# A change to a kernel

A Trainium2 kernel in Tile. Each change is traced through the code before it is run; then its result is given, and at the end why.

## The inputs

From the reference program:

~~~python
kernel_name = 'mk_prb_d2_jaxref_r8_3d2618'
~~~

The reference program's inputs, by name, type and shape:

~~~text
L0_attn_x: float32 [16, 512, 128]
L0_attn_wq_w: float32 [128, 128]
L0_attn_wk_w: float32 [128, 128]
L0_attn_wv_w: float32 [128, 128]
L0_attn_q_norm_w: float32 [128]
L0_attn_k_norm_w: float32 [128]
L0_attn_alpha_w: float32 [1, 8192]
L0_attn_theta_w: float32 [1, 8192]
L0_attn_eta_w: float32 [1, 8192]
L0_attn_mem_w0: float32 [256, 128]
L0_attn_mem_w1: float32 [128, 256]
L0_attn_mem_ln_w: float32 [128]
L0_ffn_conv_w: float32 [128, 128, 3]
L0_ffn_conv_b: float32 [128]
L0_ffn_wqkv: float32 [384, 128]
L0_ffn_bqkv: float32 [384]
L0_ffn_wo: float32 [128, 128]
L0_ffn_bo: float32 [128]
L0_ffn_ln1_g: float32 [128]
L0_ffn_ln1_b: float32 [128]
L0_ffn_gate_w: float32 [128, 8]
L0_ffn_gate_b: float32 [8]
L0_ffn_w1: float32 [8, 128, 512]
L0_ffn_b1: float32 [8, 512]
L0_ffn_w2: float32 [8, 512, 128]
L0_ffn_b2: float32 [8, 128]
L0_ffn_ln2_g: float32 [128]
L0_ffn_ln2_b: float32 [128]
L1_attn_Wqkv_w: float32 [384, 128]
L1_attn_Wqkv_b: float32 [384]
L1_attn_conv_w: float32 [128, 128, 3]
L1_attn_conv_b: float32 [128]
L1_attn_out_w: float32 [128, 128]
L1_attn_out_b: float32 [128]
L1_ffn_gate_weight: float32 [32, 128]
L1_ffn_gate_up_proj: float32 [32, 192, 128]
L1_ffn_down_proj: float32 [32, 128, 96]
~~~

## The kernel

This version passes the check below. Parts that the changes do not touch are left out, as marked.

~~~python
from contextlib import ExitStack
import numpy as np
import concourse.bass as bass
import concourse.tile as tile
from concourse import mybir
from concourse._compat import with_exitstack
F32 = mybir.dt.float32
I32 = mybir.dt.int32
FR = mybir.dt.float32r
BF = mybir.dt.bfloat16
AF = mybir.ActivationFunctionType
ALU = mybir.AluOpType
AX = mybir.AxisListType
P = 128
B, S, D = 16, 512, 128
N = B * S
TB = S // P
CHUNK = 64
NC = S // CHUNK
INTER = 256
HEADS, DH = 16, 8
NG = 4
NT8, NH = 8, 4
EXP0, DFF = 8, 512
EXP1, FF1, TOPK = 32, 96, 8
NTILE = N // P
BASE_LR = 0.01
TURN = 2750
ARRAY = 860
SCALE = 1.0 / float(np.sqrt(DH))
BIG = 3.0e38
XW = D + EXP1
ROWSA = ["qn", "kn", "mln"]
ROWS0 = ["g1", "b1n", "bv0", "bo0"]
ROWSB = ["g2", "b2n", "bv1", "bo1"]
COLS = {"cb0": 0, "bq0": 1, "bk0": 2, "bq1": 3, "bk1": 4, "cb1": 5, "iota": 6, "fb": 7}
NCOLS = 7 + EXP0 * 4
CONST = {"ident": 128, "ones": 128}
CONST0 = {"selp": 128, "mjc": 64, "mc": 8, "w3": 192}
CONST1 = {"tri": 128, "caus": 512, "eoff": 32}
PA = {"wq": 128, "wk": 128, "wv": 128, "mem": 512, "w1T": 256}
PB = {"cw": 384, "wq": 128, "wk": 128, "wv": 128, "wo": 128}
PD = {"wq": 128, "wk": 128, "wv": 128, "cw": 384, "wo": 128, "gw": 32}
def offsets(table):
    out, at = {}, 0
    for name, width in table.items():
        out[name] = (at, at + width)
        at += width
    return out, at
class Pack:
    def __init__(self, t, table):
        self.t, (self.at, _) = t, offsets(table)
    def __call__(self, name):
        lo, hi = self.at[name]
        return self.t[:, lo:hi]
def bc(ap, axis, n):
    u = ap.unsqueeze(axis)
    shape = list(u.shape)
    shape[axis] = n
    return u.to_broadcast(shape)
@with_exitstack
def network(ctx: ExitStack, tc: tile.TileContext, a, out):
    nc = tc.nc
    PSUM = bass.MemoryType.PSUM
    const = ctx.enter_context(tc.tile_pool(name="const", bufs=1))
    dram = ctx.enter_context(tc.tile_pool(name="dram", bufs=1, space=bass.MemoryType.DRAM))
    sm = ctx.enter_context(tc.tile_pool(name="sm", bufs=4))
    acc = dram.tile([N + P, D], F32, name="acc")
    ao = dram.tile([B, P, TB, D], F32, name="ao")
    x1d = dram.tile([2, B, P, S], F32, name="x1d")
    xw = dram.tile([N, XW], F32, name="xw")
    xt = dram.tile([2, B, P, S], F32, name="xt")
    ctab = dram.tile([EXP1 * NTILE, P], F32, name="ctab")
    zrow = dram.tile([2, NH, S], F32, name="zrow")
    rowd = {
        n: [dram.tile([NT8, 2, 32, S], F32, name=f"{n}{i}") for i in range(3)]
        for n in ("rq0", "rk0", "rq1", "rk1", "r2")
    }
    topd = [dram.tile([TB * 16, P], F32, name=f"top{i}") for i in range(4)]
# ... lines 80 to 84 left out
    def load(pool, name, shape):
        t = pool.tile(shape, F32, bufs=1, name="sb_" + name)
        nc.sync.dma_start(t, a[name])
        return t
    def load_rows(pool, name, names):
        t = pool.tile([P, len(names) * D], F32, bufs=1, name="sb_" + name)
        nc.sync.dma_start(t, a[name].partition_broadcast(P))
        return {n: t[:, i * D : (i + 1) * D] for i, n in enumerate(names)}
    C = Pack(load(const, "const", [P, sum(CONST.values())]), CONST)
# ... lines 94 to 97 left out
    gates0 = [const.tile([P, P], F32, name=f"pr{i}") for i in range(2)]
    for t in gates0:
        nc.gpsimd.memset(t, 0.0)
    nhalf = const.tile([P, 8], F32, name="nhalf")
    nc.gpsimd.memset(nhalf, -0.5)
    phalf = const.tile([P, 1], F32, name="phalf")
    nc.gpsimd.memset(phalf, 0.5)
    totT = const.tile([EXP1, NTILE], F32, name="totT")
    row = load_rows(const, "rowsC", ["gb"])
    def col(name, i=0):
        k = COLS[name] + i
        return cols[:, k : k + 1]
    pools, done, locks, clock, newest, cleared, held, read, cell = {}, {}, set(), [0], [None], [None], [0], [0], []
    lent = set()
    def mark(*m):
        done[m] = clock[0]
    def after(*marks, lag=0):
        while not all(m in done and clock[0] >= done[m] + lag for m in marks):
            yield
    def acquire(name):
        while name in locks:
            yield
        locks.add(name)
    def take(free, got):
        while not free:
            yield
        got.append(free.pop(0))
    def room():
        while held[0] >= pools["work"]:
            yield
    def hold(name):
        held[0] += 1
        return work(name)
    def drop():
        read[0] += 1
    def work(name):
        return pools["ps"].tile([P, 512], F32, tag="bank", bufs=5, name=name)
    def toks(ap):
        return ap.rearrange("p (t d) -> p t d", d=P)
    def flat(ap):
        return ap.rearrange("p t d -> p (t d)")
    load_ns, look_ns, array_ns, at_ffn = [0.0], [0.0], [0.0], [-9]
    def mm(o, lhsT, rhs, start=True, stop=True):
        n = int(np.prod(rhs.shape[1:]))
        if lhsT.dtype == FR:
            load_ns[0] += 0.5 * (0.45 * n + 105)
        else:
            t = 0.42 * n if lhsT.shape[-1] == 32 and n >= P else 2 * max(0.834 * n, 110)
            load_ns[0] += t
            array_ns[0] += t
        nc.tensor.matmul(o, lhsT=lhsT, rhs=rhs, start=start, stop=stop)
    def fill():
        n = int((ARRAY - array_ns[0]) / 1.67) // P * P
        if clock[0] - at_ffn[0] > 2 and n > 0 and held[0] < pools["work"]:
            o = work("fill")
            nc.tensor.matmul(o[:, 0:n], lhsT=ident, rhs=cell[0][:, 0:n], start=True, stop=True)
        array_ns[0] = 0.0
    def rsqrt(dst, src, scale, eps, n):
        t = sm.tile([P, n], F32, tag="rs_t", name="rs_t")
        nc.gpsimd.tensor_scalar(t, src, scale, eps, ALU.mult, ALU.add)
        nc.gpsimd.tensor_tensor(dst, t, nhalf[:, :n], ALU.pow)
    def moments(src, out):
        st = sm.tile([P, TB, 6], F32, tag="ln_st", name="ln_st")
        mv = sm.tile([P, TB, 2], F32, tag="ln_mv", name="ln_mv")
        rs = sm.tile([P, TB], F32, tag="ln_rs", name="ln_rs")
        for t in range(TB):
            nc.vector.bn_stats(st[:, t, :], src[:, t, :])
            nc.vector.bn_aggr(mv[:, t, :], st[:, t, :])
            if t == 1:
                yield
        rsqrt(rs, mv[:, :, 1], 1.0, 1e-5, TB)
        out.append((mv, rs))
        yield
    def layernorm(dst, src, gain=None, shift=None, on=None):
# ... lines 172 to 174 left out
        for t in range(TB):
# ... lines 176 to 178 left out
            if t % 2 == 1:
                yield
        if gain is not None:
            nc.gpsimd.tensor_tensor(dst, dst, bc(gain, 1, TB), ALU.mult)
            yield
            nc.gpsimd.tensor_tensor(dst, dst, bc(shift, 1, TB), ALU.add)
            yield
    def turn4(src, name="tp"):
        tp = work(name)
        for t in range(4):
            nc.tensor.transpose(tp[:, t * P : (t + 1) * P], src(t), ident)
        load_ns[0] += 600
        array_ns[0] += 600
        return tp
    def transpose_tokens(dst, src):
        nc.scalar.copy(dst, turn4(lambda t: src[:, t, :]))
    def rms_rows(dst, y, n, pool):
        ss = sm.tile([P, n], F32, tag="ss", name="ss")
        for t in range(n):
            sq = pool.tile([P, D], F32, tag="junk", name="sq")
            nc.scalar.activation(sq, y[:, t, :], AF.Square, accum_out=ss[:, t : t + 1])
        rsqrt(dst, ss, 1.0 / D, 1e-6, n)
    def ends(stage, name):
        yield from stage
        mark(*name)
    def idle(n):
        for _ in range(n):
            yield
    class Turns:
        def __init__(self, stages):
            self.stages, self.live, self.turn = stages, [], 0
        def run(self, until=None):
            while (self.stages or self.live) and (until is None or not until()):
                self.live += [x[1:] for x in self.stages if x[0] <= self.turn]
                self.stages = [x for x in self.stages if x[0] > self.turn]
                self.live.sort(key=lambda x: x[0])
                newest[0] = cleared[0] = None
                step = lambda x: next(x[1], StopIteration) is not StopIteration
                left = [x for x in self.live if x[0] == 0 and step(x)]
                with ExitStack() as behind:
                    if newest[0] is not None:
                        behind.enter_context(tc.issue_after(newest[0].ins))
                    left += [x for x in self.live if x[0] == 1 and step(x)]
                    if cleared[0] is not None:
                        behind.enter_context(tc.issue_after(cleared[0].ins))
                    left += [x for x in self.live if x[0] > 1 and step(x)]
                self.live = left
                self.turn += 1
                fill()
                held[0] -= read[0]
                read[0] = 0
                load_ns[0] = look_ns[0] = 0.0
                locks.discard("values")
                clock[0] = self.turn
    def padded_values(pool, i):
        vp = pool.tile([P, TB, HEADS, 32], F32, bufs=1, name=f"vp{i}")
        return ready_values(vp)
    def ready_values(vp):
        nc.gpsimd.memset(vp, 0.0)
        for j in range(2):
            nc.gpsimd.memset(
                vp.rearrange("p t (b j) x -> p (t b) j x", j=2)[:, :, j, 16 * j + DH : 16 * j + DH + 1], 1.0
            )
        free_values.append(vp)
        yield
    def split_rows(p, bias, order, dst):
        yield from acquire("split")
        hi = att.tile([P, S], FR, tag="hi", bufs=1, name="hi")
        lo = att.tile([P, S], FR, tag="lo", bufs=1, name="lo")
# ... lines 248 to 251 left out
        at = dst.rearrange("t r (d j) s -> j (t r d) s", j=4)
# ... lines 253 to 256 left out
    def project_values(w, bias, src, vp):
# ... lines 258 to 265 left out
        for j in range(2):
            nc.vector.tensor_tensor(
                v[:, :, :, j, 16 * j : 16 * j + DH], src[:, :, :, j, :], bc(b8[:, :, j, :], 1, TB), ALU.add
            )
        drop()
        yield
    def widths(causal):
        for i in range(TB):
            n = S if not causal else S - i * P
            per = {S: 1, 3 * P: 1, 2 * P: 2, P: 4}[n]
            for t in range(0, NH, per):
                yield i, n, per, t
    def rows_in(slot, c, src_q, src_k):
        q, kx, _ = slot
        for r in range(2):
            for dst, src in ((q, src_q), (kx, src_k)):
                nc.sync.dma_start(
                    dst[64 * r : 64 * r + 32, :, :].bitcast(F32),
                    src[NH * c : NH * c + NH, r].rearrange("t x s -> x t s"),
                )
            nc.sync.dma_start(q[64 * r + 32 : 64 * r + 34, :, :].bitcast(F32), zrow)
    def largest(slot, causal):
        q, k, at = slot
        yield from acquire("p1")
        nm = att.tile([P, TB, 2, NH], F32, tag="nm", bufs=2, name="nm")
        for i, n, per, t in widths(causal):
            qt = TB - 1 - i
            look_ns[0] = {S: 2050, 3 * P: 1800, 2 * P: 2450, P: 3000}[n] if causal else 1750
            sv = [work("s1")[:, 0 : per * n].rearrange("p (i n) -> p i n", i=per) for r in range(2)]
            for u in range(per):
                for r in range(2):
                    rr = slice(64 * r, 64 * r + 64)
                    mm(sv[r][:, u, :], q[rr, t + u, qt * P : (qt + 1) * P], k[rr, t + u, :n])
            for r in range(2):
                if causal and per == 1:
                    newest[0] = nc.vector.tensor_tensor_reduce(
                        out=sv[r][:, 0, :], in0=sv[r][:, 0, :], in1=row["caus"][:, S - n :], scale=1.0, scalar=-BIG,
# ... lines 303 to 305 left out
                if causal:
                    dg = sv[r][:, :, n - P : n]
                    nc.vector.tensor_tensor(dg, dg, bc(row["caus"][:, S - P :], 1, per), ALU.add)
                newest[0] = nc.vector.tensor_reduce(nm[:, qt, r, t : t + per], sv[r], AX.X, ALU.max)
            yield
        locks.remove("p1")
        padded = maxima.pop(0)
        maxima.append(padded)
        mp = padded[:, 0 : TB * 16].rearrange("p (t r i x) -> p t r i x", t=TB, r=2, i=2)
        nc.vector.tensor_scalar(mp[:, :, :, 0, :].bitcast(FR), nm, -1.0, None, ALU.mult)
# ... lines 316 to 319 left out
        yield from room()
        tp = work("tpm")
        nc.tensor.transpose(tp[:, 0:P], padded, ident)
        m = att.tile([TB * 16, P], FR, tag="m", bufs=1, name="m")
        nc.scalar.copy(m, tp[0 : TB * 16, 0:P])
        nc.sync.dma_start(at, m.bitcast(F32))
        at = at.rearrange("(a r i t) s -> r i t a s", r=2, i=2, t=NH)
        for r in range(2):
            rows = q[64 * r + 32 : 64 * r + 34, :, :].bitcast(F32)
            nc.sync.dma_start(rows.rearrange("i t (a s) -> i t a s", s=P), at[r])
        yield
    def weighted(slot, vp, c, causal, cn, name):
        q, k, _ = slot
        yield from acquire("p2")
        cnv = cn.rearrange("p t (a c j d) -> p (t a) c j d", c=2, j=2, d=DH)
        old, last = [], []
        got = []
        def values(heads):
            for head in heads:
                kt, n, t, r, e = head
                lent.discard(id(head))
                g = 2 * (t % 2) + r
                j = t // 2
                mm(
                    got[0][32 * g : 32 * g + 32, S - n :], vp[:, kt, 4 * g + 2 * c + j, :], e,
                    start=(kt == 0 and j == 0), stop=(kt == TB - 1 and j == 1),
                )
            if kt == TB - 1 and t == NH - 1:
                cs = att.tile([P, S], F32, tag="cs", bufs=1, name="cs")
                nc.scalar.copy(cs, got[0])
                locks.remove("ctx")
                last.append(cs)
        def tail(least):
            if not got and "ctx" not in locks:
                locks.add("ctx")
                got.append(pools["ps"].tile([P, 512], F32, tag="ctx", bufs=1, name="pc"))
            if got and len(old) >= least:
                locks.add("values")
                for _ in range(min(len(old) // 4, 2)):
                    values([old.pop(0) for _ in range(4)])
        for i, (kt, n, per, t) in enumerate(widths(causal)):
            while len(old) >= pools["heads"] and not got and "ctx" in locks:
                yield
            s = pools["ps"].tile([P, 2, 512], F32, tag="p2", bufs=pools["p2"], name="s2")
            sv = s[:, :, 0 : per * n].rearrange("p r (i n) -> p r i n", i=per)
            for u in range(per):
                for r in range(2):
                    rr = slice(64 * r, 64 * r + 64)
                    mm(sv[:, r, u, :], k[rr, t + u, kt * P : (kt + 1) * P], q[rr, t + u, S - n :])
            tail(pools["heads"])
            pool = pools["weights"][i % len(pools["weights"])]
            e = pool.tile([P, 2, 512], F32, tag="e", bufs=3, name="e")
            nc.scalar.activation(e[:, :, 0 : per * n], s[:, :, 0 : per * n], AF.Exp, scale=SCALE)
            ev = e[:, :, 0 : per * n].rearrange("p r (i n) -> p r i n", i=per)
            if causal:
                for r in range(2):
                    cleared[0] = nc.gpsimd.affine_select(
                        out=ev[:, r, :, 0:P], in_=ev[:, r, :, 0:P], pattern=[[0, per], [1, P]],
                        compare_op=ALU.is_ge, fill=0.0, base=0, channel_multiplier=-1,
                    )
            for u in range(per):
                for r in range(2):
                    old.append((kt, n, t + u, r, ev[:, r, u, :]))
                    if pool is pools["mid"]:
                        lent.add(id(old[-1]))
            yield
        locks.remove("p2")
        free_slots.append(slot)
        turns.stages.append((turns.turn, 2, ends(summed(old, tail, last, c, cnv), name)))
    def summed(old, tail, last, c, cnv):
        while old:
            tail(4)
            yield
        cs, = last
        yield from room()
        held[0] += 1
        tp = turn4(lambda t: cs[:, t * P : (t + 1) * P], "tpc")
        yield
        tv = tp.rearrange("p (b j x) -> p b j x", j=2, x=16)
        rec = sm.tile([P, TB * NG, 2], F32, tag="rec", name="rec")
        nc.vector.reciprocal(rec, tv[:, :, :, DH])
        nc.vector.tensor_tensor(cnv[:, :, c], tv[:, :, :, 0:DH], bc(rec, 3, DH), ALU.mult)
        drop()
        yield
    def conv(o, w, src):
        mm(o, w(1), src, stop=False)
        mm(o[:, 1:S], w(0), src[:, 0 : S - 1], start=False, stop=False)
        mm(o[:, 0 : S - 1], w(2), src[:, 1:S], start=False)
    credit, fetched = [0.0], {}
    def fetch1(w1, w2, e):
        w1[e] = ff.tile([P, DFF], F32, tag="ew1", bufs=2, name="ew1")
        nc.sync.dma_start(w1[e], a["ew1"][:, e, :])
    def fetch2(w1, w2, e):
        w2[e] = ff.tile([P, 4, D], F32, tag="ew2", bufs=2, name="ew2")
        nc.sync.dma_start(w2[e], a["ew2"][:, e])
    def fetch0(b):
        x1T = ff.tile([P, S], F32, tag="x1T", bufs=1, name="x1T")
        nc.sync.dma_start(x1T, x1d[1, b])
        fetched[b] = x1T, {}, {}
        fetch1(*fetched[b][1:], 0)
        fetch2(*fetched[b][1:], 0)
    def ffn(b):
        yield from after(("x1", b))
        ac = ff.tile([P, TB, D], F32, tag="x1", bufs=1, name="ac")
# ... lines 424 to 430 left out
        prT = ff.tile([P, P], F32, tag="y", bufs=2, name="prT")
        def gate():
# ... lines 433 to 437 left out
            mx = sm.tile([P, TB], F32, tag="mx", name="mx")
            nc.vector.tensor_tensor(pr, pgt, bc(row["gb"][:, 0:EXP0], 1, TB), ALU.add)
            drop()
            nc.vector.tensor_reduce(mx, pr, AX.X, ALU.max)
            nc.vector.tensor_tensor(pr, pr, bc(mx, 2, EXP0), ALU.subtract)
            yield
            nc.scalar.activation(pr, pr, AF.Exp)
            yield
            sp = sm.tile([P, TB], F32, tag="sp", name="sp")
            nc.vector.tensor_reduce(sp, pr, AX.X, ALU.add)
            nc.vector.reciprocal(sp, sp)
            nc.vector.tensor_tensor(pr, pr, bc(sp, 2, EXP0), ALU.mult)
            yield
            yield from room()
            ptp = work("ptp")
            nc.tensor.transpose(ptp[:, 0:P], padded, ident)
            nc.scalar.copy(prT, ptp[:, 0:P])
            yield from idle(2)
            yield from room()
            pb2 = work("pb2")
            mm(pb2, prT, eb2)
            y = ff.tile([P, TB, D], F32, tag="y", bufs=2, name="y")
# ... lines 460 to 463 left out
        def first(i):
            e, f = divmod(i, 4)
            if e + 1 < EXP0 and f < 2:
                (fetch1, fetch2)[f](w1, w2, e + 1)
            ph = work("phe")
            mm(ph, w1[e][:, f * P : (f + 1) * P], x1T)
            hs[i] = ff.tile([P, S], F32, tag="hTe", bufs=3, name="hTe")
            nc.scalar.activation(hs[i], ph, AF.Relu, bias=col("fb", i))
            if i == n - 1 and ("x1", b + 1) in done:
                fetch0(b + 1)
        def second(i):
# ... lines 475 to 478 left out
            for t in range(TB):
                nc.tensor.matmul(
                    pye[0][:, t, :], lhsT=h[:, t * P : (t + 1) * P], rhs=w2[e][:, f, :],
                    start=(f == 0 and t == 0), stop=(f == 3), skip_group_check=True,
                )
            if f == 3:
                y = ff.tile([P, TB, D], F32, tag="y", bufs=2, name="y")
# ... lines 486 to 490 left out
        for i in range(1, n):
            units += [(first, i), (second, i - 1)]
        units.append((second, n - 1))
        gating, at = gate(), 0
        while at < len(units):
            at_ffn[0] = clock[0]
            credit[0] = min(credit[0] + TURN - load_ns[0], 4000)
            more = int(max(credit[0] + 500, 0) // 1000)
            if pools["pairs"]:
                more = more // 2 * 2 if "values" not in locks or more > 3 else 0
            if credit[0] > -2000:
                more = max(more, int((look_ns[0] - load_ns[0] - 400) / 1000 + 0.7))
            for fn, u in units[at : at + more]:
                if held[0] >= pools["work"] - (fn is second and u % 4 == 0):
                    break
                fn(u)
                at += 1
                credit[0] -= 1000
            next(gating, None)
            yield
        yield
        nc.sync.dma_start(x1d[0, b], flat(ac))
        mark("ffn", b)
        yield
    ORDERED = {mybir.EngineType.PE}
    NT = B // 2
    main = ExitStack()
    att = main.enter_context(tc.tile_pool(name="att", bufs=1))
    early = main.enter_context(ExitStack())
    fa = early.enter_context(tc.tile_pool(name="fa", bufs=2, side="right"))
    ff = main.enter_context(tc.tile_pool(name="ff", bufs=1))
    ps = main.enter_context(tc.tile_pool(name="psum", bufs=1, space=PSUM))
    pools.update(ps=ps, p2=1, work=3, weights=[att], mid=None, heads=4, pairs=True)
    Wt = Pack(load(fa, "pb", [P, sum(PB.values())]), PB)
    cell.append(Wt.t)
    row.update(load_rows(fa, "rows0", ROWS0))
    free_slots, free_values = [], []
    def score_slot(pool, i, on):
        q = pool.tile([P, NH, S], FR, bufs=1, name=f"qx{i}")
        k = pool.tile([P, NH, S], FR, bufs=1, name=f"kx{i}")
        return ready_slot((q, k, topd[i]), on)
    def ready_slot(slot, on):
        for t, value in zip(slot, (0.0, 1.0)):
            on.memset(t.bitcast(F32), value)
            yield
        free_slots.append(slot)
    fresh = [score_slot(att, i, (nc.gpsimd, nc.vector, nc.gpsimd)[i]) for i in range(3)]
    fresh += [padded_values(att, i) for i in range(2)]
    maxima = [att.tile([P, P], F32, bufs=1, name=f"mp{i}") for i in range(2)]
    for t in maxima:
        nc.gpsimd.memset(t, 0.0)
    th = const.tile([P, NT, NC], F32, name="th")
    gates = const.tile([P, 2, NC], F32, name="gates")
    beta = const.tile([P, NC], F32, name="beta")
    eta = gates[:, 1, :]
    main.enter_context(tc.manual_schedule(engines=ORDERED))
    def logistic(ap):
        nc.vector.tensor_scalar(ap, ap, 0.5, 0.5, ALU.mult, ALU.add)
    def norm0(p0):
        zero = p0.tile([P, D], F32, bufs=1, name="zero")
        nc.gpsimd.memset(zero, 0.0)
        nc.sync.dma_start(acc[N : N + P, :], zero)
        nc.sync.dma_start(zrow.rearrange("i t (a s) -> (i t a) s", s=P), zero[0 : 8 * NH, :])
        C0 = Pack(load(p0, "const0", [P, sum(CONST0.values())]), CONST0)
        xnT = p0.tile([P, N], F32, bufs=1, name="xnT")
        live["xnT"] = xnT
        def one(b):
            xb = p0.tile([P, TB, D], F32, tag="xb", bufs=8, name="xb")
            with ExitStack() as first:
                if b < 4:
                    first.enter_context(tc.high_priority())
                nc.sync.dma_start(xb, x_b[b])
            yield from layernorm(xb, xb, on=(nc.vector,) if b < 4 else (nc.vector, nc.gpsimd))
            yield from room()
            transpose_tokens(xnT[:, b * S : (b + 1) * S], xb)
            nc.sync.dma_start(xt[0, b], xnT[:, b * S : (b + 1) * S])
            mark("xn", b)
            yield
        yield from side(*[one(b) for b in range(B)])
        x_bct = xnT.rearrange("p (bc t) -> p bc t", t=CHUNK)
        w3 = C0("w3").rearrange("p (t g) -> p t g", g=3)
        yield from room()
# ... lines 573 to 577 left out
        gT = p0.tile([3, P], F32, bufs=1, name="gT")
# ... lines 579 to 581 left out
        yield from room()
        pgt = work("pg3")[:, 0:3]
        nc.tensor.transpose(pgt, gT, ident[0:3, 0:3])
        g3 = p0.tile([P, 3], F32, bufs=1, name="g3")
        nc.vector.tensor_copy(g3, pgt)
        gr = p0.tile([P, 80], F32, bufs=1, name="gr")
# ... lines 588 to 591 left out
        yield from room()
        pg2 = work("pg2")
        mm(pg2[:, 0:64], C0("selp"), gr[:, 0:64])
        mm(pg2[:, 64:80], ones, gr[:, 64:80])
# ... lines 596 to 604 left out
    def silu_half(dst, lhs, w):
        yield from room()
        p = hold("pj")
        for t in range(4):
            mm(p[:, t * D : (t + 1) * D], lhs(t), w)
        nc.scalar.activation(dst, p, AF.Tanh)
        yield
        nc.vector.scalar_tensor_tensor(dst, dst, 1.0, p, ALU.add, ALU.mult)
        drop()
        yield
    def side(*parts):
        going, parts = [], list(parts)
        while parts or going:
            if parts:
                going.append(parts.pop(0))
            going = [g for g in going if next(g, StopIteration) is not StopIteration]
            yield
    def timed(*parts):
        parts, at = list(parts), 0
        while parts:
            parts = [(t, g) for t, g in parts if t > at or next(g, StopIteration) is not StopIteration]
            at += 1
            yield
    def scan(s1):
        A = Pack(load(s1, "pa", [P, sum(PA.values())]), PA)
        row.update(load_rows(s1, "rowsA", ROWSA))
        for n in ("wq", "wk", "wv"):
            nc.scalar.mul(A(n), A(n), 0.5)
# ... lines 633 to 636 left out
        surp = s1.tile([P, 2 * INTER], F32, name="surp")
        nc.gpsimd.memset(surp, 0.0)
        sln = s1.tile([P, D], F32, name="sln")
        nc.gpsimd.memset(sln, 0.0)
        def tokens_of(c):
            xc = s1.tile([P, B, CHUNK], F32, tag="gy", name="xc")
            nc.sync.dma_start(xc, xt[0].rearrange("b p (c t) -> c p b t", t=CHUNK)[c])
            return xc.rearrange("p b t -> p (b t)")
        ks = {}
        def project(c):
            xc = tokens_of(c)
            yield from idle(3)
            k = s1.tile([P, NT, D], F32, tag="k", bufs=2, name="k")
            v = s1.tile([P, NT, D], F32, tag="v", bufs=2, name="v")
            def half(dst, w, q):
                return silu_half(
                    flat(dst[:, 4 * q : 4 * q + 4, :]),
                    lambda t: xc[:, (4 * q + t) * P : (4 * q + t + 1) * P], A(w),
                )
# ... lines 656 to 658 left out
            rk = sm.tile([P, NT], F32, tag="r_k", name="r_k")
            rms_rows(rk, k, NT, s1)
            yield
            nc.gpsimd.tensor_tensor(k, k, bc(row["kn"], 1, NT), ALU.mult)
            yield
            nc.gpsimd.tensor_tensor(k, k, bc(rk, 2, D), ALU.mult)
            yield
            nc.gpsimd.tensor_tensor(v, k, v, ALU.subtract)
            yield from idle(2)
            mark("keys", c)
        def step(c):
            yield from after(("keys", c))
            k, kv = ks.pop(c)
            eb = s1.tile([P, 2 * INTER + D], F32, tag="eb", name="eb")
            def before():
                yield from idle(4)
                for s_, m_, lo, hi in ((surp, mem, 0, 2 * INTER), (sln, ln, 2 * INTER, 2 * INTER + D)):
                    nc.gpsimd.tensor_scalar(s_, s_, eta[:, c : c + 1], None, ALU.mult)
                    yield
                    nc.gpsimd.tensor_scalar(eb[:, lo:hi], m_, beta[:, c : c + 1], None, ALU.mult)
                    yield
                    nc.gpsimd.tensor_tensor(eb[:, lo:hi], eb[:, lo:hi], s_, ALU.add)
                    yield
            kT = s1.tile([P, NT * P], F32, tag="kT", name="kT")
            h = s1.tile([P, NT, INTER], F32, tag="h", name="h")
            ds = s1.tile([P, NT, INTER], F32, tag="ds", name="ds")
            hT = [s1.tile([P, 2, S], F32, tag=f"hT{q}", name=f"hT{q}") for q in range(2)]
            ry = sm.tile([P, NT], F32, tag="r_y", name="r_y")
            tr = sm.tile([P, NT], F32, tag="tr", name="tr")
            m = sm.tile([P, NT], F32, tag="m", name="m")
            yh = s1.tile([P, NT, D], F32, tag="yh", name="yh")
            g, late = [None, None], {}
            def turned(dst, src, q):
                yield from room()
                nc.scalar.copy(dst[:, q * S : (q + 1) * S], turn4(src))
                yield
            def hidden(q):
# ... lines 696 to 700 left out
                sg = s1.tile([P, 2, INTER], F32, tag="sg", bufs=2, name="sg")
# ... lines 702 to 710 left out
            def hidden_turned(q, i):
                yield from room()
                tp = turn4(lambda t: h[:, 4 * q + t, i * P : (i + 1) * P])
                nc.scalar.copy(hT[q][:, i, :], tp)
                yield
            def gradient(q):
                a4 = slice(4 * q, 4 * q + 4)
                yield from room()
                py = toks(work("py"))
                for t in range(4):
                    for i in range(2):
# ... lines 722 to 727 left out
                gt = s1.tile([P, 2, 4, D], F32, tag=f"hT{q}", name="gt")
                gq, tq = gt[:, 0], gt[:, 1]
                g[q] = gq
                yield from idle(3)
                nc.vector.tensor_tensor(yq, yq, bc(ry[:, a4], 2, D), ALU.mult)
                nc.gpsimd.tensor_tensor(tr[:, a4], ry[:, a4], th[:, a4, c], ALU.mult)
                yield
                nc.vector.tensor_tensor(gq, yq, bc(ln, 1, 4), ALU.mult)
                yield
                nc.vector.tensor_tensor(gq, gq, kv[:, a4, :], ALU.add)
                yield from after(("read", c + 1) if c + 1 < NC else ("read", c))
                if q == 0:
                    late["gy"] = s1.tile([P, NT, D], F32, tag="gy", name="gy")
# ... lines 741 to 743 left out
                yield
                nc.vector.tensor_tensor(tq, gy, bc(ln, 1, 4), ALU.mult)
                yield
                nc.gpsimd.tensor_tensor(gy, gy, bc(th[:, a4, c], 2, D), ALU.mult)
# ... lines 748 to 759 left out
            def back(q):
                yield from room()
                pp = hold("pdh").rearrange("p (t i) -> p t i", i=INTER)
                for t in range(2):
                    mm(pp[:, t, :], dyT[:, (2 * q + t) * P : (2 * q + t + 1) * P], w1)
                dq = ds[:, 2 * q : 2 * q + 2, :]
                yield
                nc.vector.tensor_tensor(dq, dq, pp, ALU.mult)
                drop()
                yield
# ... lines 770 to 775 left out
            dyT = s1.tile([P, NT * P], F32, tag="kT", name="dyT")
# ... lines 777 to 792 left out
            if c + 2 < NC:
                turns.stages.append((turns.turn, 3, project(c + 2)))
            n2 = sm.tile([P, 2], F32, tag="n2", name="n2")
            junk = s1.tile([P, 2 * INTER], F32, tag="sg", bufs=2, name="junk")
            nc.scalar.activation(junk, pgr, AF.Square, accum_out=n2[:, 0:1])
            nc.scalar.activation(junk[:, 0:D], pln, AF.Square, accum_out=n2[:, 1:2])
            gsb = s1.tile([P, 2 * INTER + D], F32, tag="kT", name="gsb")
# ... lines 800 to 803 left out
            n1 = sm.tile([P, 1], F32, tag="n1", name="n1")
            nc.vector.scalar_tensor_tensor(n1, n2[:, 1:2], 1.0 / P, n2[:, 0:1], ALU.mult, ALU.add)
            yield
            yield from room()
            pn = work("pn")[:, 0:1]
            mm(pn, ones, n1)
            cl = sm.tile([P, 1], F32, tag="cl", name="cl")
# ... lines 811 to 815 left out
            nc.vector.tensor_scalar(cl, cl, 1.0, -1.0, ALU.min, ALU.mult)
            whole, tail = slice(0, 2 * INTER), slice(2 * INTER, 2 * INTER + D)
            nc.vector.scalar_tensor_tensor(mem, gsb[:, whole], cl, eb[:, whole], ALU.mult, ALU.add)
            nc.vector.scalar_tensor_tensor(ln, gsb[:, tail], cl, eb[:, tail], ALU.mult, ALU.add)
            yield
            yield from room()
            nc.vector.scalar_tensor_tensor(surp, gsb[:, whole], cl, surp, ALU.mult, ALU.add)
            nc.vector.scalar_tensor_tensor(sln, gsb[:, tail], cl, sln, ALU.mult, ALU.add)
            pw = work("pw")[:, 0:INTER]
            for i in range(2):
                nc.tensor.transpose(pw[:, i * P : (i + 1) * P], w1[:, i * P : (i + 1) * P], ident)
            nc.scalar.copy(w1T.rearrange("p i o -> p (i o)"), pw)
            yield
        turns.stages.append((turns.turn, 3, project(0)))
        turns.stages.append((turns.turn + 12, 3, project(1)))
        for c in range(NC):
            yield from step(c)
        def readout(b):
            xb = s1.tile([P, TB, D], F32, tag=("k", "v")[b % 2], bufs=2, name="xb")
            nc.sync.dma_start(xb, x_b[b])
            xT = s1.tile([P, S], F32, tag=("hT0", "kT")[b % 2], name="xTr")
            nc.sync.dma_start(xT, xt[0, b])
            yield from idle(2)
            q = s1.tile([P, TB, D], F32, tag=("yh", "eb", "gy")[b % 3], name="rq")
            yield from silu_half(flat(q), lambda t: xT[:, t * P : (t + 1) * P], A("wq"))
            rq = sm.tile([P, TB], F32, tag="r_q", name="r_q")
            rms_rows(rq, q, TB, s1)
            nc.gpsimd.tensor_tensor(q, q, bc(row["qn"], 1, TB), ALU.mult)
            nc.gpsimd.tensor_tensor(q, q, bc(rq, 2, D), ALU.mult)
            yield from idle(5)
            yield from room()
            qT = s1.tile([P, S], F32, tag="sg", bufs=2, name="qT")
            transpose_tokens(qT, q)
            yield from idle(1)
            hT = s1.tile([P, 2, S], F32, tag=("h", "ds")[b % 2], name="hTq")
            def hidden(i):
                yield from room()
                pp = hold("ppq")
                mm(pp, w0T[:, i * P : (i + 1) * P], qT)
                nc.scalar.activation(hT[:, i, :], pp, AF.Tanh, scale=0.5)
                nc.scalar.activation(hT[:, i, :], hT[:, i, :], AF.Copy, scale=0.5, bias=0.5)
                yield
                nc.vector.tensor_tensor(hT[:, i, :], hT[:, i, :], pp, ALU.mult)
                drop()
                yield
            yield from side(hidden(0), hidden(1))
            yield from room()
            py = toks(work("pyq"))
            for t in range(TB):
                for i in range(2):
                    mm(py[:, t, :], hT[:, i, t * P : (t + 1) * P], w1T[:, i, :], start=(i == 0), stop=(i == 1))
            ry = sm.tile([P, TB], F32, tag="r_yq", name="r_yq")
            y = s1.tile([P, TB, D], F32, tag=("h", "ds")[b % 2], name="yq")
            nc.scalar.copy(y, py)
            rms_rows(ry, y, TB, s1)
            yield from idle(3)
            nc.vector.tensor_tensor(y, y, bc(ry, 2, D), ALU.mult)
            nc.gpsimd.tensor_tensor(y, y, bc(ln, 1, TB), ALU.mult)
            nc.gpsimd.tensor_tensor(y, y, q, ALU.add)
            nc.gpsimd.tensor_tensor(y, y, xb, ALU.add)
# ... lines 876 to 878 left out
        live, b = [], 0
        while live or b < B:
            if b < B:
                live.append(readout(b))
                b += 1
            for _ in range(6):
                live = [g for g in live if next(g, StopIteration) is not StopIteration]
                yield
    live = {}
    def front0(b):
# ... lines 889 to 892 left out
        else:
            xT = fa.tile([P, S], F32, tag="st", bufs=2, name="xT")
            nc.sync.dma_start(xT, xt[0, b])
            yield from idle(2)
        yield from room()
        pcv = work("pcv")
        conv(pcv, lambda j: Wt("cw")[:, j * P : (j + 1) * P], xT)
        xcT = z["xcT"] = fa.tile([P, S], F32, tag="xcT", bufs=3, name="xcT")
# ... lines 901 to 914 left out
    def tops(layer, b, i, c):
        yield from after(("rows", layer, b, i))
        got, z = [], live[layer, b]
        yield from take(free_slots, got)
        z[i, c] = got[0]
        rows_in(got[0], c, z["r2"] if i else z["rq"], z["rk"])
        yield from idle(3)
        yield from largest(got[0], layer == 1)
        mark("tops", layer, b, i, c)
    def back(layer, b, i, c):
        yield from after(("tops", layer, b, i, c), lag=5)
        yield from after(("vals", layer, b))
        z = live[layer, b]
        if c == 0:
            z["cn"] = (l1 if layer else fa).tile([P, TB, D], F32, tag="cn", bufs=2, name="cn")
        yield from weighted(z[i, c], z["vp"], c, layer == 1, z["cn"], ("back", layer, b, i, c))
    def post0(b):
        yield from after(("back", 0, b, 0, 0), ("back", 0, b, 0, 1))
        z = live.pop((0, b))
        xcT, cn = z["xcT"], z["cn"]
        free_values.append(z["vp"])
        yield from room()
        cT = fa.tile([P, S], F32, tag="st", bufs=2, name="cT")
# ... lines 938 to 945 left out
        x1 = fa.tile([P, TB, D], F32, tag="x1", bufs=1, name="x1")
        yield
        nc.vector.tensor_tensor(x1, po, bc(row["bo0"], 1, TB), ALU.add)
        drop()
        yield
# ... lines 951 to 954 left out
        x1T = fa.tile([P, S], F32, tag="st", bufs=2, name="x1T")
# ... lines 956 to 959 left out
    def experts0():
        for b in range(B):
            yield from ffn(b)
    TA = 32
    posts = [post0(b) for b in range(B)]
    turns = Turns(
        [(60, 6, experts0())]
        + [(b * TA, 4, front0(b)) for b in range(B)]
# ... lines 968 to 971 left out
    with tc.tile_pool(name="p0", bufs=1) as p0:
        turns.stages += [(t, 2, stage) for t, stage in zip((0, 8, 22, 2, 24), fresh)]
        stage = norm0(p0)
        turns.stages.append((0, 3, ends(stage, ("norm0",))))
        turns.run(until=lambda: ("norm0",) in done)
    with tc.tile_pool(name="scan", bufs=1) as s1:
        turns.stages.append((turns.turn, 3, ends(scan(s1), ("scan",))))
        turns.run(until=lambda: ("scan",) in done)
    l1 = main.enter_context(tc.tile_pool(name="l1", bufs=2))
    mw = main.enter_context(tc.tile_pool(name="mow", bufs=1))
    D1 = Pack(load(l1, "pd", [P, sum(PD.values())]), PD)
    C1 = Pack(load(l1, "const1", [P, sum(CONST1.values())]), CONST1)
    row.update(load_rows(l1, "rowsB", ROWSB), caus=C1("caus"), tri=C1("tri"))
    for _ in score_slot(l1, 3, nc.gpsimd):
        pass
    for _ in padded_values(l1, 2):
        pass
    pools["pairs"] = True
    def middle(mid, b):
        yield from after(("ffn", b))
        ac = mid.tile([P, TB, D], F32, tag="am", bufs=2, name="am")
        nc.sync.dma_start(flat(ac), x1d[0, b])
        xa = mid.tile([P, TB, D], F32, tag="st", bufs=4, name="xa")
        nc.sync.dma_start(xa, acc_b[b])
        x2 = mid.tile([P, TB, D], F32, tag="st", bufs=4, name="x2")
        yield from idle(2)
        yield from layernorm(x2, ac, row["g2"], row["b2n"])
        nc.gpsimd.tensor_tensor(x2, x2, xa, ALU.add)
        yield from idle(3)
        nc.sync.dma_start(acc_b[b], x2)
        xwt = mid.tile([P, TB, XW], F32, tag="xwt", bufs=1, name="xwt")
        xn2 = xwt[:, :, 0:D]
        yield from layernorm(xn2, x2)
        yield from idle(3)
        yield from room()
        xT = mid.tile([P, S], F32, tag="st", bufs=4, name="xT2")
        transpose_tokens(xT, xn2)
        nc.sync.dma_start(xt[1, b], xT)
        mark("x2", b)
        yield from idle(2)
        yield from room()
        prl = work("prl")[:, 0 : TB * EXP1].rearrange("p (t e) -> p t e", e=EXP1)
        for t in range(TB):
            mm(prl[:, t, :], xT[:, t * P : (t + 1) * P], D1("gw"))
        lg = sm.tile([P, TB, EXP1], F32, tag="lg", name="lg")
        nc.scalar.copy(lg, prl)
        yield
        t8 = sm.tile([P, TB, TOPK], F32, tag="t8", name="t8")
        lr = sm.tile([P, TB, EXP1], F32, tag="lr", name="lr")
        for t in range(TB):
            nc.vector.max(t8[:, t, :], lg[:, t, :])
            nc.vector.match_replace(lr[:, t, :], t8[:, t, :], lg[:, t, :], -BIG)
            if t == 1:
                yield
        yield
        nc.vector.tensor_tensor(lr, lr, lg, ALU.not_equal)
        nc.vector.tensor_tensor(lg, lg, bc(t8[:, :, 0], 2, EXP1), ALU.subtract)
        yield
        nc.scalar.activation(lg, lg, AF.Exp)
        yield from room()
        pct = work("pct")[:, 0:P]
        mm(pct, lr.rearrange("p t e -> p (t e)"), row["tri"])
        ct = mid.tile([P, P], F32, tag="st", bufs=4, name="ct")
        nc.scalar.copy(ct, pct)
        for t in range(TB):
            of = ct[EXP1 * t : EXP1 * (t + 1), :]
            nc.sync.dma_start(ctab_v[:, b * TB + t, :], of)
            nc.sync.dma_start(totT[:, b * TB + t : b * TB + t + 1], of[:, P - 1 : P])
        yield
        nc.vector.tensor_tensor(lg, lg, lr, ALU.mult)
        sw = sm.tile([P, TB], F32, tag="sw", name="sw")
        nc.vector.tensor_reduce(sw, lg, AX.X, ALU.add)
        nc.vector.reciprocal(sw, sw)
        nc.vector.tensor_tensor(xwt[:, :, D:], lg, bc(sw, 2, EXP1), ALU.mult)
        nc.sync.dma_start(xw_b[b], xwt)
        mark("xw", b)
        yield
    def front1(b):
        yield from after(("x2", b))
        got = []
        yield from take(free_values, got)
        z = live[1, b] = {"vp": got[0]}
        xT = l1.tile([P, S], F32, tag="st", bufs=2, name="xT")
        nc.sync.dma_start(xT, xt[1, b])
        yield from idle(3)
        for n, order in (("q", (0, 0, 1, 1)), ("k", (0, 1, 0, 1))):
            yield from room()
            pj = hold("pj" + n)
            mm(pj, D1("w" + n), xT)
            z["r" + n] = rowd[f"r{n}1"][b % 3]
            yield from split_rows(pj, col(f"b{n}1"), order, z["r" + n])
        mark("rows", 1, b, 0)
        yield from project_values(D1("wv"), row["bv1"], xT, z["vp"])
        mark("vals", 1, b)
    def between(b):
        yield from after(("back", 1, b, 0, 0), ("back", 1, b, 0, 1))
        z = live[1, b]
        yield from room()
        cT = l1.tile([P, S], F32, tag="st", bufs=2, name="cT")
        transpose_tokens(cT, z["cn"])
        yield from idle(2)
# ... lines 1073 to 1078 left out
    def last(b):
        yield from after(("back", 1, b, 1, 0), ("back", 1, b, 1, 1))
        z = live.pop((1, b))
        free_values.append(z["vp"])
        yield from room()
        cT = l1.tile([P, S], F32, tag="st", bufs=2, name="cT")
# ... lines 1085 to 1091 left out
        xo = l1.tile([P, TB, D], F32, tag="st", bufs=2, name="xo")
        nc.vector.tensor_tensor(xo, po, bc(row["bo1"], 1, TB), ALU.add)
        drop()
        if ("counted",) in done:
            nc.sync.dma_start(ao[b], xo)
        else:
            x2 = l1.tile([P, TB, D], F32, tag="st", bufs=2, name="xs")
# ... lines 1099 to 1107 left out
    istar = mw.tile([P, EXP1], F32, name="istar")
    base = mw.tile([P, EXP1], F32, name="base")
    rowi = mw.tile([P, EXP1], I32, name="rowi")
    tok = mw.tile([P, EXP1], F32, name="tok")
    def moe(mo):
# ... lines 1113 to 1115 left out
        while s_ < NTILE:
            nxt = mo.tile([EXP1, NTILE], F32, tag=f"cum{s_}", bufs=1, name=f"cum{s_}")
            nc.vector.tensor_copy(nxt[:, 0:s_], cur[:, 0:s_])
            nc.vector.tensor_tensor(nxt[:, s_:], cur[:, s_:], cur[:, : NTILE - s_], ALU.add)
            cur, s_ = nxt, 2 * s_
        per = 512 // NTILE
        def places(u):
            es = slice(u * per, (u + 1) * per)
            bd = ff.tile([EXP1, per, NTILE], F32, tag="ew1", bufs=2, name="bd")
            nc.vector.tensor_tensor(bd, bc(cur, 1, per), bc(memE[:, es], 2, NTILE), ALU.mult)
            yield
            yield from room()
# ... lines 1128 to 1130 left out
            le = ff.tile([P, per, NTILE], F32, tag="ew2", bufs=2, name="le")
# ... lines 1132 to 1137 left out
            nc.vector.tensor_reduce(base[:, es], le, AX.X, ALU.max)
        yield from side(*[places(u) for u in range(EXP1 // per)])
        nc.vector.tensor_scalar(base, base, -1.0, col("iota"), ALU.mult, ALU.add)
        rowf = mo.tile([P, EXP1], F32, tag="rowf", bufs=1, name="rowf")
# ... lines 1142 to 1144 left out
        def count(e):
            lt = mo.tile([P, P], F32, tag="lt", name="lt")
            nc.vector.tensor_scalar(
                lt, gts[e], base[:, e : e + 1], None, ALU.is_le, ALU.add, accum_out=tok[:, e : e + 1]
            )
        for e in range(EXP1):
            gt = mo.tile([P, P], F32, tag="gt", bufs=12, name="gt")
            nc.gpsimd.indirect_dma_start(
                out=gt, out_offset=None, in_=ctab,
                in_offset=bass.IndirectOffsetOnAxis(ap=rowi[:, e : e + 1], axis=0),
                bounds_check=EXP1 * NTILE - 1, oob_is_err=True,
            )
            gts.append(gt)
            if e >= 8:
                count(e - 8)
# ... lines 1160 to 1167 left out
        gidf = mo.tile([P, EXP1], F32, tag="gidf", bufs=1, name="gidf")
        nc.vector.tensor_scalar(gidf, tok, float(N - 1), None, ALU.min)
        gidx = mo.tile([P, EXP1], I32, tag="gidx", bufs=1, name="gidx")
        nc.vector.tensor_copy(gidx, gidf)
        inv = mo.tile([P, EXP1], F32, tag="inv", bufs=1, name="inv")
        nc.vector.tensor_scalar(inv, tok, float(N), col("iota"), ALU.is_ge, ALU.mult)
        nc.vector.scalar_tensor_tensor(inv, tok, float(N), inv, ALU.min, ALU.add)
        sidx = mo.tile([P, EXP1], I32, tag="sidx", bufs=1, name="sidx")
        nc.vector.tensor_copy(sidx, inv)
        yield
        def fetch(e2):
            es = slice(2 * e2, 2 * e2 + 2)
            gu = mo.tile([P, 2, 2 * FF1], F32, tag="gu", bufs=3, name="gu")
            nc.sync.dma_start(gu, a["gu"][:, es, :])
            dn = mo.tile([FF1, 2, D], F32, tag="dn", bufs=3, name="dn")
            nc.sync.dma_start(dn, a["dn"][:, es, :])
            xg = mo.tile([P, 2, XW], F32, tag="xg", bufs=3, name="xg")
            ahead.append((gu, dn, xg))
            for i in range(2):
                e = 2 * e2 + i
                nc.gpsimd.indirect_dma_start(
                    out=xg[:, i, :], out_offset=None, in_=xw,
                    in_offset=bass.IndirectOffsetOnAxis(ap=gidx[:, e : e + 1], axis=0),
                    bounds_check=N - 1, oob_is_err=True,
                )
                yield
        def pair(e2, gu, dn, xg):
            yield from room()
            tp = work("tpx")[:, 0 : 2 * P]
            for i in range(2):
                nc.tensor.transpose(tp[:, i * P : (i + 1) * P], xg[:, i, 0:D], ident)
            xgT = mo.tile([P, 2, P], F32, tag="xgT", name="xgT")
            nc.scalar.copy(xgT.rearrange("p i c -> p (i c)"), tp)
            yield
            yield from room()
            pgu = work("pgu")[0:FF1, :].rearrange("p (u i c) -> p u i c", u=2, i=2)
            for u in range(2):
                for i in range(2):
                    mm(pgu[:, u, i, :], gu[:, i, u * FF1 : (u + 1) * FF1], xgT[:, i, :])
            pgs = ff.tile([FF1, 2, 2, P], F32, tag="y", bufs=2, name="pgs")
            he = mo.tile([FF1, 2, P], F32, tag="he", name="he")
# ... lines 1209 to 1218 left out
            eo = mo.tile([P, 2, D], F32, tag="eo", name="eo")
# ... lines 1220 to 1227 left out
            for i in range(2):
# ... lines 1229 to 1231 left out
                nc.gpsimd.indirect_dma_start(
                    out=acc, out_offset=bass.IndirectOffsetOnAxis(ap=sidx[:, e : e + 1], axis=0),
                    in_=eo[:, i, :], in_offset=None,
                    bounds_check=N + P - 1, oob_is_err=True, compute_op=ALU.add,
                )
            yield
        ahead, going = [], [side(fetch(0), fetch(1))]
        yield from idle(2)
        at = e2 = 0
        while going or e2 < EXP1 // 2:
            if at % 3 == 2 and e2 < EXP1 // 2:
                going.append(pair(e2, *ahead.pop(0)))
                if e2 + 2 < EXP1 // 2:
                    going.append(fetch(e2 + 2))
                e2 += 1
            going = [g for g in going if next(g, StopIteration) is not StopIteration]
            at += 1
            yield
        mark("moe")
    def total(b):
# ... lines 1252 to 1255 left out
        x1 = ff.tile([P, TB, D], F32, tag="hTe", bufs=3, name="fin")
        nc.sync.dma_start(x1, acc_b[b])
        x2 = ff.tile([P, TB, D], F32, tag="hTe", bufs=3, name="fin2")
# ... lines 1259 to 1264 left out
    def begun(b, i, c):
        early = 0 if b < B - 1 else 12 if i else 16 + 8 * c
        return t0 + b * TBB + 20 + 66 * i + 11 * c - early
    turns.stages += (
        [(t0 + b * TBB + 14, 4, front1(b)) for b in range(B)]
        + [(begun(b, i, c), 0, tops(1, b, i, c)) for b in range(B) for i in range(2) for c in range(2)]
# ... lines 1271 to 1274 left out
    with tc.tile_pool(name="mid", bufs=1) as mid:
        turns.stages += [(t0 + b * TBB, 4, middle(mid, b)) for b in range(B)]
        pools.update(weights=[att, mid], mid=mid, heads=8)
        turns.run(until=lambda: ("x1", B - 1) in done)
        turns.run(until=lambda: not any(x[1] in posts for x in turns.live))
        cell[0] = D1.t
        early.close()
        fb = main.enter_context(tc.tile_pool(name="fb", bufs=1, side="right"))
        turns.run(until=lambda: ("xw", B - 1) in done)
        pools.update(weights=[att, fb])
        turns.run(until=lambda: not lent)
    with tc.tile_pool(name="mo", bufs=2) as mo:
# ... lines 1287 to 1291 left out
def head_of(t, r):
    return 4 * (2 * (t % 2) + r) + 2 * (t // 4) + (t % 4) // 2
ORDER = [DH * head_of(t, r) + d for t in range(NT8) for r in range(2) for d in range(DH)]
# ... lines 1295 to 1371 left out
def kernel(**inputs):
# ... lines 1373 to 1376 left out
    for name, v in layouts(inputs).items():
        arrays[f"in_{name}"] = v
        args[name] = nc.dram_tensor(
            f"in_{name}", v.shape, mybir.dt.from_np(v.dtype), kind="ExternalInput"
        ).ap()
    out = nc.dram_tensor("out_0", (B, S, D), F32, kind="ExternalOutput").ap()
# ... lines 1383 to 1387 left out
~~~

## The check

Each version is built for the chip and then run in the instruction-level simulator with its race detector on. The run must end, and the outputs must be finite and agree with the reference within bounds. A version can fail by a data race, a semaphore race, a deadlock, NaN or inf, wrong values, a read of memory that it has not written, or a refusal by the build. The simulator fills memory that was never written with NaN and refuses most reads of bytes that still belong to an earlier tile. Tile gives a tile its slot at its first write; tiles of one tag take their slots in the order in which the code first writes them, while other ready work may be reordered; a deadlock over slots is found when the kernel is built.

## Change 1, to the kernel above

~~~diff
--- before.py
+++ after.py
@@ -368,7 +368,7 @@
                     mm(sv[:, r, u, :], k[rr, t + u, kt * P : (kt + 1) * P], q[rr, t + u, S - n :])
             tail(pools["heads"])
             pool = pools["weights"][i % len(pools["weights"])]
-            e = pool.tile([P, 2, 512], F32, tag="e", bufs=3, name="e")
+            e = pool.tile([P, 2, 512], F32, tag="e", bufs=1 if pool is fa else 3, name="e")
             nc.scalar.activation(e[:, :, 0 : per * n], s[:, :, 0 : per * n], AF.Exp, scale=SCALE)
             ev = e[:, :, 0 : per * n].rearrange("p r (i n) -> p r i n", i=per)
             if causal:
@@ -382,10 +382,11 @@
                     old.append((kt, n, t + u, r, ev[:, r, u, :]))
                     if pool is pools["mid"]:
                         lent.add(id(old[-1]))
+            if kt == TB - 1 and t + per == NH:
+                turns.stages.append((turns.turn, 2, ends(summed(old, tail, last, c, cnv), name)))
             yield
         locks.remove("p2")
         free_slots.append(slot)
-        turns.stages.append((turns.turn, 2, ends(summed(old, tail, last, c, cnv), name)))
     def summed(old, tail, last, c, cnv):
         while old:
             tail(4)
@@ -520,7 +521,7 @@
     fa = early.enter_context(tc.tile_pool(name="fa", bufs=2, side="right"))
     ff = main.enter_context(tc.tile_pool(name="ff", bufs=1))
     ps = main.enter_context(tc.tile_pool(name="psum", bufs=1, space=PSUM))
-    pools.update(ps=ps, p2=1, work=3, weights=[att], mid=None, heads=4, pairs=True)
+    pools.update(ps=ps, p2=1, work=3, weights=[att, att, att, fa], mid=None, heads=8, pairs=True)
     Wt = Pack(load(fa, "pb", [P, sum(PB.values())]), PB)
     cell.append(Wt.t)
     row.update(load_rows(fa, "rows0", ROWS0))
@@ -1013,11 +1014,11 @@
         prl = work("prl")[:, 0 : TB * EXP1].rearrange("p (t e) -> p t e", e=EXP1)
         for t in range(TB):
             mm(prl[:, t, :], xT[:, t * P : (t + 1) * P], D1("gw"))
-        lg = sm.tile([P, TB, EXP1], F32, tag="lg", name="lg")
+        lg = xwt[:, :, D:]
         nc.scalar.copy(lg, prl)
         yield
         t8 = sm.tile([P, TB, TOPK], F32, tag="t8", name="t8")
-        lr = sm.tile([P, TB, EXP1], F32, tag="lr", name="lr")
+        lr = mid.tile([P, TB, EXP1], F32, tag="lr", bufs=1, name="lr")
         for t in range(TB):
             nc.vector.max(t8[:, t, :], lg[:, t, :])
             nc.vector.match_replace(lr[:, t, :], t8[:, t, :], lg[:, t, :], -BIG)
@@ -1042,7 +1043,7 @@
         sw = sm.tile([P, TB], F32, tag="sw", name="sw")
         nc.vector.tensor_reduce(sw, lg, AX.X, ALU.add)
         nc.vector.reciprocal(sw, sw)
-        nc.vector.tensor_tensor(xwt[:, :, D:], lg, bc(sw, 2, EXP1), ALU.mult)
+        nc.vector.tensor_tensor(lg, lg, bc(sw, 2, EXP1), ALU.mult)
         nc.sync.dma_start(xw_b[b], xwt)
         mark("xw", b)
         yield
~~~

### Trace

1. Hunks in order.
   - `e`: in pool `fa`, tag "e" now gets `bufs=1`; in every other pool it stays at 3. The shape is [P,2,512] F32, 4096 B per partition.
   - `weighted`: the `summed` stage is appended inside the last loop trip, before its `yield`, instead of after `locks.remove("p2")`.
   - `pools.update`: the first weight list is [att, att, att, fa], and `heads` goes from 4 to 8.
   - `middle`: `lg` becomes the view `xwt[:, :, D:]`; `lr` moves from `sm` (4 slots) to `mid` (1 slot).
   - `middle`: the last multiply is done in place on `lg`, and `xwt` is then stored.

2. Slots of `e` in layer 0. `widths(False)` gives n=512, per=1 and 16 trips, and each trip appends 2 heads. Trips 0, 1, 2 take att slots 0, 1, 2, and trip 3 takes the `fa` slot; `old` is then 8. At trip 4 `tail(8)` sees 8 and pops `min(8 // 4, 2)` = 2 groups of 4, so `old` is 0 before `e` is written. Trips 4 to 7 reuse the same four slots. Trips 8 and 12 pop likewise. Trips 12 to 15 leave 8 heads in all four slots. Within one call the four slots suffice exactly.

3. Can a call reach trip 4 without `got`? `while len(old) >= pools["heads"] and not got and "ctx" in locks: yield` holds it before the new `s` is made; then `tail` takes "ctx". No values are skipped and no fifth tile is opened.

4. Boundary between two calls: does PE order close a cycle? PE is in `ORDERED`, so its instructions keep program order. Let the last trip be turn T. In T+1 the next call can hold "p2" and run trip 0: `mm(sv...)`, then `e` in att slot 0, which the old call's values have not read yet. Its exp must wait for those matmuls. Were trip 1 of the new call to put its score matmuls ahead of them, those would wait for the single "p2" tile, which waits for that exp: a cycle. The placement of `summed` therefore decides it.

5. Placement. The append is made in turn T with start `turns.turn`, so `run` admits it at the top of T+1. Its priority is 2. Even if the next call runs ahead of it in T+1, only trip 0 does so, because a trip ends in `yield`. In T+1 `summed` runs `tail(4)`: `old` is 8, two groups go, and all 8 heads are issued. PE order is scores(new 0), values(old), then scores(new 1) in T+2. Scores(new 0) need only the p2 tile, freed by exp(15), whose `fa` slot was freed by the trip-12 values. The exp of new trip 0 then gets its slot. The cycle does not form, whereas with the old append in T+1 values(old) would come in T+2, possibly behind scores(new 1).

6. Does the append fire once, and at the right time? Non-causal: kt=3, t=3, per=1 gives 4 == NH. Causal: the last trip has n=128, per=4, t=0, so 0+4 == NH. Both are the final trip only. It follows the `old.append` loop, so `old` is complete; `values` binds its own kt and t. `last` is filled when (kt=3, t=3) is consumed, before `cs, = last`. The mark still comes when `summed` ends.

7. `issue_after` edges: might an affine_select waiting on a slot hold up Pool work that values(old) need? In layer 0 `causal` is false, so `cleared` stays None. In the causal loop the trips carry 2 heads eight times, then 4, 4 and 8 heads; the pop at trip 10 leaves one tile open. The next trip 0 finds a free att slot. `newest` depends on "bank" tiles, not on `e`.

8. Pool switch. With [att, mid], taken at any trip, a group of four has at most three att tiles, and mid has 3 slots. From layer 0 into layer 1 the old call leaves at most three att tiles. If it leaves three, trip 0 waits and step 5 frees it. `early.close()` comes after ("x1", B-1) and after every `posts` stage, which wait for both layer-0 backs, so no `fa` head is left. `fa` is bound in the enclosing function before any stage runs.

9. `lg` in `xwt`. Who writes these bytes before the first read? `nc.scalar.copy(lg, prl)` covers all [P,4,32]; `xn2` is columns 0 to 127, disjoint from 128 to 159. `max`, `match_replace`, the subtract, Exp, the product with `lr` and the final multiply each use the same view in order, and Tile tracks those dependencies. The store reads it last. In-place operations have identical input and output patterns, and all later dims step within a partition. The PSUM operand sits only in the ScalarE copy, which may read it.

10. `lr` with one slot. Batch b+1's `match_replace` waits for batch b's `pct` matmul and `lg * lr`. On PE, `pct` of b+1 needs the new `lr`; `middle(b)` stands earlier in the stage list and the code runs `pct` of b first. The single `xwt` already makes b+1's second layernorm wait for b's store, which follows `lg * lr`. Only the read by `pct(b)` is new, and it waits on nothing of b+1. `lr` is whole and contiguous for `rearrange("p t e -> p (t e)")`, as before.

11. Space. `fa` gains 4096 B. `sm` loses 2 tags × 4 × 512 = 4096 B. So the p0 and scan phases balance exactly. In the mid phase `mid` gains 512 B. Printed tiles there, in bytes: att 85760, ff 22528, fa 26112, l1 41216, mw 512, mid 27648, sm 3456 and const 3232, about 210460 against about 208 KiB. Lines of front0, post0, split_rows and others are left out, so the total cannot be closed; the visible part leaves about 2.3 KiB after a growth of 512 B. The Trainium skill's SBUF page gives about 208 KiB usable. This stays a residual risk of a build refusal.

12. Weighing. The riskiest access is the next call's first att `e` while all four old tiles are still unread; it is closed by the `turns.stages.append` before the last `yield`, which puts the old values ahead of the next trip's scores on PE. The `middle` aliasing writes before it reads, and values are unchanged. What remains is the 512 B in the mid phase and the unseen lines. The forecast is a pass.

Verdict before the run: it passes the check (chance of passing: 80 in 100).

### Result

The version passed the check. It also gave the right result on a Trainium2 chip.

## Why change 1 passed

A near version deadlocked:

~~~text
DeadlockException: Deadlock detected!
Tile ew1_2733 (needed by I-2734, InstDMACopy from kernel.py::411) is waiting for a slot of tag 'ew1' (without tag= or offset=, a tile's tag is its name) of pool 'ff' (bufs=2); all of that tag's slots are held by ew1_2190, ew1_2398.
Tile ew2_2842 (needed by I-2843, InstDMACopy from kernel.py::414) is waiting for a slot of tag 'ew2' (without tag= or offset=, a tile's tag is its name) of pool 'ff' (bufs=2); all of that tag's slots are held by ew2_2192, ew2_2404.
[cut]
~~~

From that version to this one:

~~~diff
--- before.py
+++ after.py
@@ -383,8 +383,9 @@
                     if pool is pools["mid"]:
                         lent.add(id(old[-1]))
+            if kt == TB - 1 and t + per == NH:
+                turns.stages.append((turns.turn, 2, ends(summed(old, tail, last, c, cnv), name)))
             yield
         locks.remove("p2")
         free_slots.append(slot)
-        turns.stages.append((turns.turn, 2, ends(summed(old, tail, last, c, cnv), name)))
     def summed(old, tail, last, c, cnv):
         while old:
~~~

The tight place is the boundary between two layer-0 calls of `weighted`. With `heads=8`, a call ends with 8 heads unread, in all three att slots and the one fa slot of "e". The next call's trip-0 exp therefore waits for the old value matmuls. Its trip-1 scores wait for the single "p2" tile that this exp frees. PE keeps program order, so the old values must stand before the trip-1 scores.

The append before the last trip's `yield` ensures it. `run` admits `summed` at the next turn, where `tail(4)` issues `min(8 // 4, 2)` groups, all 8 heads. The next call can get at most trip 0 ahead of them.

In the near version the append followed that `yield`, so `summed` joined one turn later and trip-1 scores could precede the old values. Its printed message names only "ew1" and "ew2" loads waiting in `ff`. Likely these are victims: matmuls that read the held tiles sit behind the stuck PE. The message is cut and does not name the p2/e pair.

The original kernel also appended late, but with `heads=4` it left two of three att tiles unread, so trip 0 had a free slot. The rule comes from the code (`ORDERED`, `bufs`, append position), not from a skill page.

The trace in hindsight. Step 5 decided it, after step 4 set up the cycle; it also foresaw that a late append could put the old values behind the trip-1 scores, which fits the near version's deadlock. Recounted: 16 non-causal trips leave 8 heads in 4 tiles; causal trips carry eight times 2, then 4, 4 and 8 heads. The printed tiles of step 11 add to about 210460 bytes against about 208 KiB, and its doubt about space is settled by the build. That total lacks the tiles of left-out lines. The priority of `back` is also left out, but step 5 allowed either order within the turn.

To carry over. When a change lets a call end with every slot of a tag unread, check on the in-order engine that the releasing reads are issued before the first instruction of the next call that waits, directly or through another tile, for one of those slots (here the trip-1 scores). Count the turns from where the finishing stage is appended to where it first runs.
